# Finer hand-off of the high and low halves of K between ScalarE and VectorE, with a reordered VectorE loop body

A Trainium2 kernel in raw Bass, reviewed for correctness before it was run.

## The reference

~~~python
import numpy as np
import jax
import jax.numpy as jnp
def _softmax(x, axis=-1):
    return jax.nn.softmax(x, axis=axis)
def _gelu(x):
    return jax.nn.gelu(x, approximate=True)
def _silu(x):
    return jax.nn.silu(x)
def _sigmoid(x):
    return jax.nn.sigmoid(x)
def _layernorm(x, axis=-1, eps=1e-05):
    m = jnp.mean(x, axis=axis, keepdims=True)
    v = jnp.var(x, axis=axis, keepdims=True)
    return (x - m) / jnp.sqrt(v + eps)
def _scatter_add(tgt, idx, src, axis=0):
    return tgt.at[idx].add(src)
def _segment_sum(src, seg, n):
    return jax.ops.segment_sum(src, seg, n)
kernel_name = 'mk_lm_tower_d1_tok_ids1024_r4_1e805e'
def setup_inputs(seed: int=0):
    np.random.seed(seed)
    _w = jnp.asarray
    def _rec_inputs():
        import jax
        import jax.numpy as jnp
        _rk = jax.random.key(seed)
        x = jax.random.randint(jax.random.fold_in(_rk, 1), (64, 128), 0, 12564, jnp.int32)
        return x
    x = _rec_inputs()
    def _L0_tok_setup():
        import jax, jax.numpy as jnp
        import numpy as np
        VOCAB, EMBED_DIM, R = (50257, 256, 16)
        ALPHA = 32
        BATCH, SEQ = (8, 1024)
        key = jax.random.key(seed)
        k1, k2, k3, k4 = jax.random.split(key, 4)
        x = jax.random.randint(k1, (BATCH, SEQ), 0, VOCAB, dtype=jnp.int64)
        W = jax.random.normal(k2, (VOCAB, EMBED_DIM), dtype=jnp.float32)
        A = jax.random.normal(k3, (VOCAB, R), dtype=jnp.float32) * 0.01
        B = jax.random.normal(k4, (R, EMBED_DIM), dtype=jnp.float32)
        return {'x': x, 'W': W, 'A': A, 'B': B}
    _L0_tok_all = _L0_tok_setup()
    _L0_tok_in = {k: v for k, v in _L0_tok_all.items() if k in ('W', 'A', 'B')}
    del _L0_tok_all
    def _L0_attn_setup():
        import jax, jax.numpy as jnp
        import numpy as np
        D_MODEL = 256
        NUM_HEADS = 16
        DK = D_MODEL // NUM_HEADS
        key = jax.random.key(seed)
        kx, kq, kk, kv, ko = jax.random.split(key, 5)
        B, S = (4, 512)
        bound = float(np.sqrt(6.0 / (D_MODEL + D_MODEL)))
        uni = lambda k: jax.random.uniform(k, (D_MODEL, D_MODEL), jnp.float32, -bound, bound)
        return {'x': jax.random.normal(kx, (B, S, D_MODEL), jnp.float32), 'q_heads': uni(kq), 'k_heads': uni(kk), 'v_heads': uni(kv), 'output_proj': uni(ko)}
    _L0_attn_all = _L0_attn_setup()
    _L0_attn_in = {k: v for k, v in _L0_attn_all.items() if k in ('q_heads', 'k_heads', 'v_heads', 'output_proj')}
    del _L0_attn_all
    def _L0_ffn_setup():
        import jax, jax.numpy as jnp
        import numpy as np
        E = 16
        G = 4
        EPG = E // G
        K = 4
        TOPK_GROUP = 2
        PER_GROUP_K = K // TOPK_GROUP
        def _route(xf, router_w, correction_bias):
            S = xf.shape[0]
            logits = xf @ router_w.T
            scores = jax.nn.sigmoid(logits)
            sb = scores + correction_bias
            grp_top = jax.lax.top_k(sb.reshape(S, G, EPG), PER_GROUP_K)[0]
            group_scores = grp_top.sum(axis=-1)
            _, group_idx = jax.lax.top_k(group_scores, TOPK_GROUP)
            group_mask = jnp.zeros((S, G), sb.dtype).at[jnp.arange(S)[:, None], group_idx].set(1.0)
            score_mask = jnp.broadcast_to(group_mask[:, :, None], (S, G, EPG)).reshape(S, E)
            masked = jnp.where(score_mask > 0, sb, -jnp.inf)
            _, topk_idx = jax.lax.top_k(masked, K)
            w = jnp.take_along_axis(scores, topk_idx, axis=1)
            w = w / (w.sum(axis=-1, keepdims=True) + 1e-20)
            return (topk_idx, w, scores)
        key = jax.random.key(seed)
        ks = jax.random.split(key, 9)
        B, T, C, H, HS = (2, 256, 256, 64, 512)
        std = 0.02
        return {'x': jax.random.normal(ks[0], (B, T, C), jnp.float32), 'router_w': jax.random.normal(ks[1], (E, C), jnp.float32) * std, 'correction_bias': jnp.zeros((E,), jnp.float32), 'gate_w': jax.random.normal(ks[2], (E, C, H), jnp.float32) * std, 'up_w': jax.random.normal(ks[3], (E, C, H), jnp.float32) * std, 'down_w': jax.random.normal(ks[4], (E, H, C), jnp.float32) * std, 'shared_gate_w': jax.random.normal(ks[5], (HS, C), jnp.float32) * std, 'shared_up_w': jax.random.normal(ks[6], (HS, C), jnp.float32) * std, 'shared_down_w': jax.random.normal(ks[7], (C, HS), jnp.float32) * std}
    _L0_ffn_all = _L0_ffn_setup()
    _L0_ffn_in = {k: v for k, v in _L0_ffn_all.items() if k in ('router_w', 'correction_bias', 'gate_w', 'up_w', 'down_w', 'shared_gate_w', 'shared_up_w', 'shared_down_w')}
    del _L0_ffn_all
    return {'x': x, 'L0_tok_W': _L0_tok_in['W'], 'L0_tok_A': _L0_tok_in['A'], 'L0_tok_B': _L0_tok_in['B'], 'L0_attn_q_heads': _L0_attn_in['q_heads'], 'L0_attn_k_heads': _L0_attn_in['k_heads'], 'L0_attn_v_heads': _L0_attn_in['v_heads'], 'L0_attn_output_proj': _L0_attn_in['output_proj'], 'L0_ffn_router_w': _L0_ffn_in['router_w'], 'L0_ffn_correction_bias': _L0_ffn_in['correction_bias'], 'L0_ffn_gate_w': _L0_ffn_in['gate_w'], 'L0_ffn_up_w': _L0_ffn_in['up_w'], 'L0_ffn_down_w': _L0_ffn_in['down_w'], 'L0_ffn_shared_gate_w': _L0_ffn_in['shared_gate_w'], 'L0_ffn_shared_up_w': _L0_ffn_in['shared_up_w'], 'L0_ffn_shared_down_w': _L0_ffn_in['shared_down_w']}
def reference(x, L0_tok_W, L0_tok_A, L0_tok_B, L0_attn_q_heads, L0_attn_k_heads, L0_attn_v_heads, L0_attn_output_proj, L0_ffn_router_w, L0_ffn_correction_bias, L0_ffn_gate_w, L0_ffn_up_w, L0_ffn_down_w, L0_ffn_shared_gate_w, L0_ffn_shared_up_w, L0_ffn_shared_down_w):
    import jax
    import jax.numpy as jnp
    def _L0_tok_ref(x, W, A, B):
        import jax, jax.numpy as jnp
        import numpy as np
        VOCAB, EMBED_DIM, R = (50257, 256, 16)
        ALPHA = 32
        BATCH, SEQ = (8, 1024)
        scale = ALPHA / R
        origin_out = W[x]
        lora_out = scale * (A[x] @ B)
        return origin_out + lora_out
    def _L0_attn_ref(x, q_heads, k_heads, v_heads, output_proj):
        import jax, jax.numpy as jnp
        import numpy as np
        D_MODEL = 256
        NUM_HEADS = 16
        DK = D_MODEL // NUM_HEADS
        B, S, _ = x.shape
        def proj(W):
            return (x @ W.T).reshape(B, S, NUM_HEADS, DK).transpose(0, 2, 1, 3)
        q, k, v = (proj(q_heads), proj(k_heads), proj(v_heads))
        scale = 1.0 / jnp.sqrt(jnp.asarray(DK, x.dtype))
        scores = jnp.einsum('bhqd,bhkd->bhqk', q, k) * scale
        causal = jnp.triu(jnp.ones((S, S), bool), k=1)
        scores = jnp.where(causal, jnp.asarray(-jnp.inf, scores.dtype), scores)
        attn = jax.nn.softmax(scores, axis=-1)
        out = jnp.einsum('bhqk,bhkd->bhqd', attn, v)
        out = out.transpose(0, 2, 1, 3).reshape(B, S, D_MODEL)
        return out @ output_proj.T
    def _L0_ffn_ref(x, router_w, correction_bias, gate_w, up_w, down_w, shared_gate_w, shared_up_w, shared_down_w):
        import jax, jax.numpy as jnp
        import numpy as np
        E = 16
        G = 4
        EPG = E // G
        K = 4
        TOPK_GROUP = 2
        PER_GROUP_K = K // TOPK_GROUP
        def _route(xf, router_w, correction_bias):
            S = xf.shape[0]
            logits = xf @ router_w.T
            scores = jax.nn.sigmoid(logits)
            sb = scores + correction_bias
            grp_top = jax.lax.top_k(sb.reshape(S, G, EPG), PER_GROUP_K)[0]
            group_scores = grp_top.sum(axis=-1)
            _, group_idx = jax.lax.top_k(group_scores, TOPK_GROUP)
            group_mask = jnp.zeros((S, G), sb.dtype).at[jnp.arange(S)[:, None], group_idx].set(1.0)
            score_mask = jnp.broadcast_to(group_mask[:, :, None], (S, G, EPG)).reshape(S, E)
            masked = jnp.where(score_mask > 0, sb, -jnp.inf)
            _, topk_idx = jax.lax.top_k(masked, K)
            w = jnp.take_along_axis(scores, topk_idx, axis=1)
            w = w / (w.sum(axis=-1, keepdims=True) + 1e-20)
            return (topk_idx, w, scores)
        B, T, C = x.shape
        S = B * T
        xf = x.reshape(S, C)
        sg = xf @ shared_gate_w.T
        su = xf @ shared_up_w.T
        shared_out = jax.nn.silu(sg) * su @ shared_down_w.T
        topk_idx, w, _scores = _route(xf, router_w, correction_bias)
        combine = jnp.zeros((S, E), xf.dtype).at[jnp.arange(S)[:, None], topk_idx].add(w)
        g = jnp.einsum('sc,ech->esh', xf, gate_w)
        u = jnp.einsum('sc,ech->esh', xf, up_w)
        h = jax.nn.silu(g) * u
        hw = h * combine.T[:, :, None]
        routed = jnp.einsum('esh,ehc->sc', hw, down_w)
        return (shared_out + routed).reshape(B, T, C)
    h = _L0_tok_ref(x, L0_tok_W, L0_tok_A, L0_tok_B)
    h = h + _L0_attn_ref(_layernorm(h, axis=-1), L0_attn_q_heads, L0_attn_k_heads, L0_attn_v_heads, L0_attn_output_proj)
    h = h + _L0_ffn_ref(_layernorm(h, axis=-1), L0_ffn_router_w, L0_ffn_correction_bias, L0_ffn_gate_w, L0_ffn_up_w, L0_ffn_down_w, L0_ffn_shared_gate_w, L0_ffn_shared_up_w, L0_ffn_shared_down_w)
    return h
_drawn_inputs = setup_inputs
def setup_inputs(seed=0):
    import zlib
    import numpy as np
    out = dict(_drawn_inputs(seed))
    spreads = {'L0_ffn_correction_bias': (0.0, 0.8)}
    factors = {'L0_ffn_router_w': 8.0,
     'L0_ffn_gate_w': 8.0,
     'L0_ffn_up_w': 8.0,
     'L0_ffn_down_w': 8.0,
     'L0_ffn_shared_gate_w': 8.0,
     'L0_ffn_shared_up_w': 8.0,
     'L0_ffn_shared_down_w': 8.0}
    for name, (base, spread) in spreads.items():
        noise = np.random.default_rng([zlib.crc32(name.encode()), seed]).standard_normal(out[name].shape)
        drawn = base * np.exp(spread * noise) if base else spread * noise
        out[name] = jnp.asarray(drawn.astype(out[name].dtype))
    for name, factor in factors.items():
        out[name] = (out[name] * factor).astype(out[name].dtype)
    return out
~~~

## The kernel before

This version passed the check below.

Parts that the change does not touch are left out, as marked.

~~~python
from contextlib import ExitStack
import numpy as np
import concourse.bass as bass
from concourse import mybir
ALU = mybir.AluOpType
ACT = mybir.ActivationFunctionType
AX_X = mybir.AxisListType.X
F32 = mybir.dt.float32
F32R = mybir.dt.float32r
I32 = mybir.dt.int32
P = 128
SEQS = 64
PAIRS = SEQS // 2
D = 256
KC = D // P
HEADS = 16
DK = D // HEADS
RANK = 16
LORA_SCALE = 2.0
EPS = 1e-5
E = 16
EG = 4
HID = 16 * 64 + 512
CH = HID // P
CH_ROUTED = 16 * 64 // P
CHUNKS = tuple(range(CH_ROUTED, CH)) + tuple(range(CH_ROUTED))
SHARED = CH - CH_ROUTED
GT = 4
GROUPS = SEQS // GT
TOK = GT * P
NEVER = 3.0e38
W_COLS = 3 * CH * D
PIECE = W_COLS // PAIRS
PASSES = ((0, 0), (0, 1), (1, 0))
# ... lines 35 to 44 left out
def build(nc, idx_d, emb_d, lora_a_d, lora_b_d, attn_w_d, ffn_w_d, router_d, bias_d, ident_d, const_d, sel_d, out_d):
    with ExitStack() as whole:
        def keep(name, shape, dt=F32):
            return whole.enter_context(nc.sbuf_tensor(name, shape, dt))
# ... lines 49 to 57 left out
def attention_block(nc, ctx, h, ffn_hi, ffn_lo, ident, idx_d, emb_d, lora_a_d, lora_b_d, attn_w_d, ffn_w_d,
                    ident_d, const_d):
    def sb(name, shape, dt=F32):
        return ctx.enter_context(nc.sbuf_tensor(name, shape, dt))
    def bank(name):
        return ctx.enter_context(nc.psum_tensor(name, [P, 512], F32))
    def sem(name):
        return ctx.enter_context(nc.semaphore(name))
    mask = sb("mask", [P, P])
    parity = sb("parity", [P, 2])
    head_sel = sb("head_sel", [HEADS, KC, P])
    idx = sb("idx", [P, SEQS], I32)
# ... lines 70 to 83 left out
    qT = sb("qT", [P, 2, KC, 2 * P], F32R)
    kT = sb("kT", [P, 2, KC, 2, 2 * P], F32R)
    v_wide = sb("v_wide", [P, 2, HEADS, 2 * DK])
    probs = sb("probs", [P, HEADS, P])
# ... lines 88 to 97 left out
    attn_ps = bank("attn_ps")
    misc_ps = bank("misc_ps")
    const_in, b_in, w_in, idx_in = sem("const_in"), sem("b_in"), sem("w_in"), sem("idx_in")
    rows_in, piece_in = sem("rows_in"), sem("piece_in")
# ... lines 102 to 111 left out
    a_hi = sem("a_hi")
    exps, turn_even_out, v_out, x_hi, q_hi, k_hi = (sem("exps"), sem("turn_even_out"), sem("v_out"), sem("x_hi"),
                                                    sem("q_hi"), sem("k_hi"))
    block = ctx.enter_context(nc.Block())
    @block.sync
    def _(sp):
# ... lines 118 to 122 left out
        sp.dma_start(mask[:], const_d[:, 0:P]).then_inc(const_in, 16)
        sp.dma_start(parity[:], const_d[:, P:P + 2]).then_inc(const_in, 16)
        sp.dma_start(head_sel[:], const_d[0:HEADS, P + 2:P + 2 + KC * P].rearrange("h (c m) -> h c m", c=KC)
                     ).then_inc(const_in, 16)
# ... lines 127 to 149 left out
            pool.wait_ge(piece_hi, i + 1)
            nc.gpsimd.tensor_tensor(ffn_lo[:, at], piece[:], ffn_hi[:, at].bitcast(F32),
                                    ALU.subtract).then_inc(piece_lo, 1)
        nc.gpsimd.memset(xn[:, 0, :], 0.0).then_inc(zeros_set, 1)
        nc.gpsimd.memset(a_rows[:], 0.0).then_inc(zeros_set, 1)
        nc.gpsimd.memset(minus_half[:], -0.5).then_inc(zeros_set, 1)
        nc.gpsimd.memset(v_wide[:], 0.0).then_inc(zeros_set, 1)
        nc.gpsimd.memset(recip[:], 0.0).then_inc(zeros_set, 1)
        pool.wait_ge(zeros_set, 5)
        pool.wait_ge(idx_in, 16)
        gather(0)
        root(0)
        gather(1)
        root(1)
        gather(2)
        def body(i, roots=True, gathers=True):
            split_piece(i)
            if roots:
                root(i + 2)
            if gathers:
                gather(i + 3)
        body(0)
        with pool.Fori(1, PAIRS - 3) as i:
            body(i)
        body(PAIRS - 3, gathers=False)
        body(PAIRS - 2, roots=False, gathers=False)
        body(PAIRS - 1, roots=False, gathers=False)
    @block.tensor
    def _(pe):
        def turn_a(pair):
            pe.wait_ge(rows_in, 64 * (pair + 1))
            for s in range(2):
                mm = nc.tensor.transpose(attn_ps[:, D + s * P:D + (s + 1) * P], a_rows[:, s, :], ident[:])
            mm.then_inc(a_turned, 1)
        def lora(pair):
            pe.wait_ge(a_out, pair + 1)
            need(pe, turn_odd_out, 4 * (pair - 1))
            for s in range(2):
                for n, (a, b) in enumerate(PASSES):
                    mm = nc.tensor.matmul(turn_ps[1][:, s * D:(s + 1) * D], a_T[:, a, s * P:(s + 1) * P],
                                          lora_b[:, b], start=(n == 0), stop=(n == 2))
            mm.then_inc(lora_done, 1)
        def turn_x(pair):
            pe.wait_ge(normed, 2 * pair + 2)
            need(pe, v_out, pair)
            for s in range(2):
                for k in range(KC):
                    mm = nc.tensor.transpose(misc_ps[:, (2 * k + s) * P:(2 * k + s + 1) * P],
                                             xn[:, s, k * P:(k + 1) * P], ident[:])
            mm.then_inc(x_turned, 1)
        def project(pair, w, ps):
            for m in range(KC):
                for k in range(KC):
                    for n, (a, b) in enumerate(PASSES):
                        mm = nc.tensor.matmul(ps[:, m * D:(m + 1) * D], attn_w[:, a, w, k, m * P:(m + 1) * P],
                                              xT[:, b, k, :], start=(k == 0 and n == 0),
                                              stop=(k == KC - 1 and n == 2))
            return mm
        def project_k(pair):
            pe.wait_ge(x_hi, pair + 1)
            pe.wait_ge(x_lo, pair + 1)
            project(pair, 1, misc_ps).then_inc(k_done, 1)
        def project_q(pair):
            need(pe, turn_even_out, 4 * pair - 2)
            project(pair, 0, turn_ps[0]).then_inc(q_done, 1)
        def project_v(pair):
            pe.wait_ge(k_hi, pair + 1)
            pe.wait_ge(k_lo, pair + 1)
            for s in range(2):
                for k in range(KC):
                    for n, (a, b) in enumerate(PASSES):
                        mm = nc.tensor.matmul(misc_ps[:, s * D:(s + 1) * D], xT[:, a, k, s * P:(s + 1) * P],
                                              attn_w[:, b, 2, k, :], start=(k == 0 and n == 0),
                                              stop=(k == KC - 1 and n == 2))
            mm.then_inc(v_done, 1)
        def scores(n, s, half):
            groups = (2 * half, 2 * half + 1)
            for g in groups:
                need(pe, masked, 4 * n - 3 + g)
            for c in range(KC):
                for t, (a, b) in enumerate(PASSES):
                    for g in groups:
                        r = 32 * g
                        mm = nc.tensor.matmul(
                            scores_ps[g][:, c * 2 * P:(c + 1) * 2 * P].rearrange("p (e k) -> p e k", e=2),
                            qT[r:r + 32, a, c, s * P:(s + 1) * P], kT[r:r + 32, b, c, :, s * P:(s + 1) * P],
                            start=(t == 0), stop=(t == 2))
                        if c == KC - 1 and t == 2:
                            mm.then_inc(scores_done, 1)
        def turn_probs(n, g):
            pe.wait_ge(exps, 4 * n + g + 1)
            for j in range(4):
                mm = nc.tensor.transpose(turn_ps[g % 2][:, j * P:(j + 1) * P], probs[:, 4 * g + j, :], ident[:])
            mm.then_inc(turned, 1)
        def turn_recip(n):
            pe.wait_ge(recip_done, n + 1)
            need(pe, added, n)
            nc.tensor.transpose(attn_ps[:, D:D + P], recip[:], ident[:]).then_inc(recip_turned, 1)
        def attend(n, s):
            pe.wait_ge(recip_T_out, n + 1)
            pe.wait_ge(turn_even_out, 2 * n + 2)
            pe.wait_ge(turn_odd_out, 2 * n + 2)
            for c in range(KC):
                nc.tensor.matmul(attn_ps[:, D + c * P:D + (c + 1) * P], head_sel[:, c, :], recip_T[:],
                                 start=True, stop=True)
            for c in range(KC):
                for e in range(2):
                    for g in range(4):
                        mm = nc.tensor.matmul(attn_ps[32 * g:32 * g + 32, c * P:(c + 1) * P],
                                              v_wide[:, s, 8 * c + 2 * g + e, :], probs_T[:, slot(g, c, e), :],
                                              start=(e == 0), stop=(e == 1))
            mm.then_inc(attn_done, 1)
        def project_out(n):
            pe.wait_ge(attn_lo, n + 1)
            for c in range(KC):
                for t, (a, b) in enumerate(PASSES):
                    mm = nc.tensor.matmul(attn_ps[:, 0:D], attn_r[:, a, c * P:(c + 1) * P], attn_w[:, b, 3, c, :],
                                          start=(c == 0 and t == 0), stop=(c == KC - 1 and t == 2))
            mm.then_inc(out_done, 1)
        def qk_read(pair):
            pe.wait_ge(q_hi, pair + 1)
            pe.wait_ge(q_lo, pair + 1)
            pe.wait_ge(k_hi, pair + 1)
            pe.wait_ge(k_lo, pair + 1)
        pe.wait_ge(const_in, 64)
        pe.wait_ge(zeros_set, 5)
        turn_a(0)
        pe.wait_ge(b_scaled, 2)
        lora(0)
        turn_x(0)
        pe.wait_ge(a_out, 1)
        turn_a(1)
        pe.wait_ge(w_hi, 1)
        pe.wait_ge(w_lo, 1)
        project_k(0)
        project_q(0)
        pe.wait_ge(embedded, 2)
        lora(1)
        project_v(0)
        qk_read(0)
        scores(0, 0, 0)
        scores(0, 0, 1)
        def body(i, first=False, following=True, after=True):
            a, b, before = 2 * i, 2 * i + 1, 2 * i - 1
            need(pe, turn_even_out, 4 * i)
            turn_probs(a, 0)
            if following:
                pe.wait_ge(embedded, 2 * i + 4)
            else:
                pe.wait_ge(turn_odd_out, 4 * i)
            turn_probs(a, 1)
            scores(b, 1, 0)
            if not first:
                project_out(before)
            if following:
                turn_x(i + 1)
            pe.wait_ge(turn_even_out, 2 * a + 1)
            turn_probs(a, 2)
            pe.wait_ge(turn_odd_out, 2 * a + 1)
            turn_probs(a, 3)
            if following:
                project_k(i + 1)
            if first:
                pe.wait_ge(a_out, 2)
            turn_recip(a)
            scores(b, 1, 1)
            if following:
                project_q(i + 1)
            attend(a, 0)
            if following:
                pe.wait_ge(q_hi, i + 2)
                pe.wait_ge(q_lo, i + 2)
            else:
                pe.wait_ge(turn_even_out, 2 * a + 2)
            turn_probs(b, 0)
            pe.wait_ge(turn_odd_out, 2 * a + 2)
            turn_probs(b, 1)
            if following:
                qk_read(i + 1)
                scores(b + 1, 0, 0)
            if after:
                pe.wait_ge(attn_normed, a + 1)
                turn_a(i + 2)
            project_out(a)
            if following:
                project_v(i + 1)
            pe.wait_ge(turn_even_out, 2 * b + 1)
            turn_probs(b, 2)
            pe.wait_ge(turn_odd_out, 2 * b + 1)
# ... lines 339 to 354 left out
    def _(dve):
        def mask_scores(n, *groups):
            for g in groups:
                need_before(dve, w_lo, 1, (scores_done, 4 * n + g + 1), (turned, 4 * n - 3 + g))
                for j in range(4):
                    last = nc.vector.tensor_tensor_reduce(
                        probs[:, 4 * g + j, :], scores_ps[g][:, j * P:(j + 1) * P], mask[:], 1.0, NEVER,
                        ALU.add, ALU.min, neg_max[:, 4 * g + j:4 * g + j + 1])
                last.then_inc(masked, 1)
        def invert_sums(n):
            dve.wait_ge(exps, 4 * n + 4)
# ... lines 366 to 370 left out
            nc.vector.tensor_copy(recip_T[:], attn_ps[0:HEADS, D:D + P]).then_inc(recip_T_out, 1)
        def norm_attention(n):
            dve.wait_ge(attn_done, n + 1)
            nc.vector.tensor_copy(recip_rows[:], attn_ps[:, D:2 * D]).then_inc(recip_rows_out, 1)
            dve.wait_ge(recip_rows_out, n + 1)
            nc.vector.tensor_tensor(attn[:], attn_ps[:, 0:D], recip_rows[:], ALU.mult).then_inc(attn_normed, 1)
            dve.wait_ge(attn_normed, n + 1)
            need(dve, out_done, n)
            nc.vector.tensor_copy(attn_r[:, 0, :], attn[:]).then_inc(attn_hi, 1)
            dve.wait_ge(attn_hi, n + 1)
            nc.vector.tensor_tensor(attn_r[:, 1, :], attn[:], attn_r[:, 0, :].bitcast(F32),
                                    ALU.subtract).then_inc(attn_lo, 1)
        def low_a(pair):
            dve.wait_ge(a_hi, pair + 1)
            need(dve, lora_done, pair)
            nc.vector.tensor_tensor(a_T[:, 1], attn_ps[:, D:D + 2 * P], a_T[:, 0].bitcast(F32),
                                    ALU.subtract).then_inc(a_out, 1)
        def embed(pair):
            dve.wait_ge(lora_done, pair + 1)
            dve.wait_ge(rows_in, 64 * (pair + 1))
            for s in range(2):
                n = 2 * pair + s
                nc.vector.tensor_tensor(h[:, n, :], turn_ps[1][:, s * D:(s + 1) * D], emb_rows[:, s, :],
                                        ALU.add).then_inc(embedded, 1)
            for s in range(2):
                n = 2 * pair + s
                need_before(dve, w_lo, 1, (embedded, n + 1))
                nc.vector.bn_stats(stats[:, s, :], h[:, n, :]).then_inc(stats_done, 1)
        def average(pair):
            for s in range(2):
                n = 2 * pair + s
                need_before(dve, w_lo, 1, (stats_done, n + 1))
                nc.vector.bn_aggr(mean_var[:, s, :], stats[:, s, :]).then_inc(mv_done, 1)
            dve.wait_ge(mv_done, 2 * pair + 2)
            need(dve, rstd_ready, pair)
            nc.vector.tensor_scalar(var_eps[:], mean_var[:, :, 1], EPS, None, ALU.add).then_inc(eps_added, 1)
        def norm(pair):
            dve.wait_ge(rstd_ready, pair + 1)
            need(dve, x_turned, pair)
            for s in range(2):
                n = 2 * pair + s
                nc.vector.tensor_scalar(xn[:, s, :], h[:, n, :], mean_var[:, s, 0:1], rstd[:, s:s + 1],
                                        ALU.subtract, ALU.mult).then_inc(normed, 1)
        def add_attention(n):
            dve.wait_ge(out_done, n + 1)
            nc.vector.tensor_tensor(h[:, n, :], attn_ps[:, 0:D], h[:, n, :], ALU.add).then_inc(added, 1)
        def copy_turned(n, g):
            dve.wait_ge(turned, 4 * n + g + 1)
            need(dve, attn_done, n)
            nc.vector.tensor_copy(probs_T[:, 4 * g:4 * g + 4, :],
                                  turn_ps[1][:].rearrange("p (j q) -> p j q", j=4)).then_inc(turn_odd_out, 1)
        def low_x(pair):
            dve.wait_ge(x_turned, pair + 1)
            dve.wait_ge(x_hi, pair + 1)
            need(dve, v_done, pair)
            nc.vector.tensor_tensor(xT[:, 1].rearrange("p k n -> p (k n)"), misc_ps[:],
                                    xT[:, 0].rearrange("p k n -> p (k n)").bitcast(F32),
                                    ALU.subtract).then_inc(x_lo, 1)
        def low_q(pair):
            need(dve, scores_done, 8 * pair)
            dve.wait_ge(q_hi, pair + 1)
            nc.vector.scalar_tensor_tensor(out=qT[:, 1], in0=turn_ps[0][:].rearrange("p (c n) -> p c n", c=KC),
                                           scalar=-DK ** -0.5, in1=qT[:, 0].bitcast(F32), op0=ALU.mult,
                                           op1=ALU.subtract).then_inc(q_lo, 1)
        def low_k(pair):
            need(dve, scores_done, 8 * pair)
            dve.wait_ge(k_hi, pair + 1)
            for e in range(2):
                last = nc.vector.scalar_tensor_tensor(
                    out=kT[:, 1, :, e, :], in0=misc_ps[:].rearrange("p (c n) -> p c n", c=KC),
                    scalar=parity[:, e:e + 1], in1=kT[:, 0, :, e, :].bitcast(F32), op0=ALU.mult, op1=ALU.subtract)
            last.then_inc(k_lo, 1)
        dve.wait_ge(b_in, 16)
        dve.wait_ge(zeros_set, 1)
        nc.vector.tensor_scalar(lora_b[:, 0], xn[:, 0, :], LORA_SCALE, None, ALU.mult).then_inc(b_scaled, 1)
        dve.wait_ge(b_scaled, 1)
        nc.vector.scalar_tensor_tensor(out=lora_b[:, 1], in0=xn[:, 0, :], scalar=LORA_SCALE,
                                       in1=lora_b[:, 0].bitcast(F32), op0=ALU.mult,
                                       op1=ALU.subtract).then_inc(b_scaled, 1)
        dve.wait_ge(w_hi, 1)
        nc.vector.tensor_tensor(attn_w[:, 1].rearrange("p w k n -> p (w k n)"), probs[:].rearrange("p a b -> p (a b)"),
                                attn_w[:, 0].rearrange("p w k n -> p (w k n)").bitcast(F32),
                                ALU.subtract).then_inc(w_lo, 1)
        dve.wait_ge(const_in, 64)
        dve.wait_ge(zeros_set, 5)
        dve.wait_ge(w_lo, 1)
        low_a(0)
        embed(0)
        average(0)
        norm(0)
        low_x(0)
        low_a(1)
        low_k(0)
        low_q(0)
        embed(1)
        average(1)
        norm(1)
        mask_scores(0, 0, 1, 2, 3)
        def body(i, first=False, following=True, after=True):
            a, b, before = 2 * i, 2 * i + 1, 2 * i - 1
            copy_turned(a, 1)
            if following:
                low_x(i + 1)
            mask_scores(b, 0)
            if not first:
                add_attention(before)
            invert_sums(a)
            mask_scores(b, 1)
            copy_turned(a, 3)
            turn_recip(a)
            mask_scores(b, 2, 3)
            if following:
                low_q(i + 1)
                low_k(i + 1)
            norm_attention(a)
            copy_turned(b, 1)
            if following:
                mask_scores(b + 1, 0, 1)
            if after:
                low_a(i + 2)
            add_attention(a)
            invert_sums(b)
            copy_turned(b, 3)
            turn_recip(b)
            if following:
                mask_scores(b + 1, 2)
            if after:
                embed(i + 2)
                average(i + 2)
            norm_attention(b)
            if after:
                norm(i + 2)
            if following:
                mask_scores(b + 1, 3)
        body(0, first=True)
        with dve.Fori(1, PAIRS - 2) as i:
            body(i)
        body(PAIRS - 2, after=False)
        body(PAIRS - 1, following=False, after=False)
        add_attention(SEQS - 1)
    @block.scalar
    def _(act):
        def exponents(n, g):
            act.wait_ge(masked, 4 * n + g + 1)
            if g == 0:
                need(act, recip_done, n)
            for j in range(4 * g, 4 * g + 4):
                last = nc.scalar.activation(probs[:, j, :], probs[:, j, :], ACT.Exp, bias=neg_max[:, j:j + 1],
                                            scale=-1.0, accum_out=sums[:, j:j + 1])
            last.then_inc(exps, 1)
        def copy_turned(n, g):
            act.wait_ge(turned, 4 * n + g + 1)
            need(act, attn_done, n)
            nc.scalar.activation(probs_T[:, 4 * g:4 * g + 4, :], turn_ps[0][:].rearrange("p (j q) -> p j q", j=4),
                                 ACT.Copy).then_inc(turn_even_out, 1)
        def widen_v(pair, s):
            act.wait_ge(v_done, pair + 1)
            need(act, attn_done, 2 * pair - 1 + s)
            for e in range(2):
                last = nc.scalar.activation(
                    v_wide[:, s].rearrange("p (j e) w -> p j e w", e=2)[:, :, e, e * DK:(e + 1) * DK],
                    misc_ps[:, s * D:(s + 1) * D].rearrange("p (x e w) -> p x e w", e=2, w=DK)[:, :, e, :], ACT.Copy)
            if s == 1:
                last.then_inc(v_out, 1)
        def high_a(pair, out_before):
            act.wait_ge(a_turned, pair + 1)
            need(act, out_done, out_before)
            need(act, lora_done, pair)
            nc.scalar.activation(a_T[:, 0], attn_ps[:, D:D + 2 * P], ACT.Copy).then_inc(a_hi, 1)
        def high_x(pair):
            act.wait_ge(x_turned, pair + 1)
            need(act, v_done, pair)
            nc.scalar.activation(xT[:, 0].rearrange("p k n -> p (k n)"), misc_ps[:], ACT.Copy).then_inc(x_hi, 1)
        def high_q(pair):
            act.wait_ge(q_done, pair + 1)
            need(act, scores_done, 8 * pair)
            nc.scalar.activation(qT[:, 0], turn_ps[0][:].rearrange("p (c n) -> p c n", c=KC), ACT.Copy,
                                 scale=-DK ** -0.5).then_inc(q_hi, 1)
        def high_k(pair):
            act.wait_ge(k_done, pair + 1)
            need(act, scores_done, 8 * pair)
            for e in range(2):
                last = nc.scalar.activation(kT[:, 0, :, e, :], misc_ps[:].rearrange("p (c n) -> p c n", c=KC),
                                            ACT.Copy, scale=parity[:, e:e + 1])
            last.then_inc(k_hi, 1)
        high_a(0, 0)
        act.wait_ge(w_in, 16)
        nc.scalar.activation(attn_w[:, 0].rearrange("p w k n -> p (w k n)"), probs[:].rearrange("p a b -> p (a b)"),
                             ACT.Copy).then_inc(w_hi, 1)
        act.wait_ge(const_in, 64)
        act.wait_ge(zeros_set, 5)
        high_x(0)
        high_a(1, 0)
        high_k(0)
        high_q(0)
        widen_v(0, 0)
        widen_v(0, 1)
        exponents(0, 0)
        exponents(0, 1)
        def body(i, following=True, after=True):
            a, b = 2 * i, 2 * i + 1
            copy_turned(a, 0)
            exponents(a, 2)
            exponents(a, 3)
            if following:
                high_x(i + 1)
            copy_turned(a, 2)
            exponents(b, 0)
            if following:
                high_k(i + 1)
                high_q(i + 1)
            exponents(b, 1)
            copy_turned(b, 0)
            exponents(b, 2)
            exponents(b, 3)
            if after:
                high_a(i + 2, a + 1)
            copy_turned(b, 2)
            if following:
                exponents(b + 1, 0)
                widen_v(i + 1, 0)
                exponents(b + 1, 1)
                widen_v(i + 1, 1)
        body(0)
        with act.Fori(1, PAIRS - 2) as i:
            body(i)
        body(PAIRS - 2, after=False)
        body(PAIRS - 1, following=False, after=False)
def expert_block(nc, ctx, h, ffn_hi, ffn_lo, ident, router_d, bias_d, sel_d, out_d):
    def sb(name, shape, dt=F32):
        return ctx.enter_context(nc.sbuf_tensor(name, shape, dt))
    def bank(name):
        return ctx.enter_context(nc.psum_tensor(name, [P, 512], F32))
    def sem(name):
        return ctx.enter_context(nc.semaphore(name))
    parts = [w[:].rearrange("p (t n) -> p t n", t=3) for w in (ffn_hi, ffn_lo)]
    gate_w = [w[:, 0, :].rearrange("p (k n) -> p k n", k=KC) for w in parts]
    up_w = [w[:, 1, :].rearrange("p (k n) -> p k n", k=KC) for w in parts]
    down_w = [w[:, 2, :].rearrange("p (c n) -> p c n", c=CH) for w in parts]
    router_raw = sb("router_raw", [P, KC, P])
    router_w = sb("router_w", [P, 2, KC, P], F32R)
    expert_sel_raw = sb("expert_sel_raw", [2 * E, CH_ROUTED, P])
    expert_sel = sb("expert_sel", [2 * E, CH_ROUTED, P], F32R)
    bias = sb("bias", [P, E])
    earlier = sb("earlier", [P, E, E])
    minus_half = sb("minus_half2", [P, GT])
    stats = sb("stats2", [P, GT, 6])
    mean_var = sb("mean_var2", [P, GT, 2])
    var_eps = sb("var_eps2", [P, GT])
    rstd = sb("rstd2", [P, GT])
    xn = sb("xn2", [P, GT, D])
# ... lines 622 to 649 left out
    out_ps = [bank(f"out_ps{k}") for k in range(2)]
    misc_ps = bank("misc_ps2")
    const_in, stored = sem("const2_in"), sem("stored")
    zeros_set, rstd_ready = sem("zeros2_set"), sem("rstd2_ready")
# ... lines 654 to 687 left out
    def _(pe):
        def turn_x(g, k):
# ... lines 690 to 695 left out
            for t in range(GT):
                mm = nc.tensor.transpose(misc_ps[:, t * P:(t + 1) * P], xn[:, t, k * P:(k + 1) * P], ident[:])
            mm.then_inc(x_turned, 1)
        def logits(g, parity):
            pe.wait_ge(x_hi, 2 * g + 2)
            pe.wait_ge(x_lo, 2 * g + 2)
            for k in range(KC):
                for n, (a, b) in enumerate(PASSES):
                    mm = nc.tensor.matmul(misc_ps[:], router_w[:, a, k, :], xT[:, parity, b, k, :],
                                          start=(k == 0 and n == 0), stop=(k == KC - 1 and n == 2))
            mm.then_inc(logits_done, 1)
        def turn_scores(g):
            need_before(pe, zeros_set, 4, (scored, g + 1))
            for t in range(GT):
                mm = nc.tensor.transpose(misc_ps[:, t * E:(t + 1) * E], score_T[:, t * P:(t + 1) * P],
                                         ident[0:E, 0:E])
            mm.then_inc(score_turned, 1)
        def turn_combine(g):
            pe.wait_ge(combined, g + 1)
            pe.wait_ge(score_out, g + 1)
            for t in range(GT):
                mm = nc.tensor.transpose(misc_ps[:, t * P:(t + 1) * P], combine_r[:, t, :], ident[:])
            mm.then_inc(combine_turned, 1)
        def spread(g, c):
# ... lines 720 to 722 left out
            nc.tensor.matmul(combine_ps[:], expert_sel[:, c, :], combine_T[:], start=True,
                             stop=True).then_inc(spread_done, 1)
        def up_or_gate(g, parity, c, w, ps):
            for k in range(KC):
                for n, (a, b) in enumerate(PASSES):
                    mm = nc.tensor.matmul(ps[:], w[a][:, k, c * P:(c + 1) * P], xT[:, parity, b, k, :],
                                          start=(k == 0 and n == 0), stop=(k == KC - 1 and n == 2))
            return mm
        def down(g, p):
# ... lines 732 to 742 left out
            mm.then_inc(down_done, 1)
        def experts(g, parity, first=False, routes=True):
            for p, c in enumerate(CHUNKS):
                need(pe, silu_done, CH * g + p - 1)
                up_or_gate(g, parity, c, gate_w, gate_ps[p % 2]).then_inc(gate_done, 1)
                if c < CH_ROUTED:
                    spread(g, c)
                need(pe, hid_done, CH * g + p - 1)
                up_or_gate(g, parity, c, up_w, up_ps[p % 2]).then_inc(up_done, 1)
                if routes and p in (2, 3):
                    turn_x(g + 1, p - 2)
                if routes and p == 4:
                    logits(g + 1, 1 - parity)
                if routes and p == 5:
                    turn_scores(g + 1)
# ... lines 758 to 778 left out
    def _(dve):
        STEPS = 18 + 4 * GT
        def measure_rows(g):
            for t in range(GT):
                last = nc.vector.bn_stats(stats[:, t, :], h[:, GT * g + t, :])
            last.then_inc(step, 1)
        def average_rows(g):
            need_before(dve, zeros_set, 4, (step, STEPS * g + 1))
            for t in range(GT):
                last = nc.vector.bn_aggr(mean_var[:, t, :], stats[:, t, :])
            last.then_inc(step, 1)
            dve.wait_ge(step, STEPS * g + 2)
            nc.vector.tensor_scalar(var_eps[:], mean_var[:, :, 1], EPS, None, ALU.add).then_inc(eps_added, 1)
        def norm_rows(g):
            dve.wait_ge(rstd_ready, g + 1)
            need(dve, x_turned, 2 * g)
            for t in range(GT):
                last = nc.vector.tensor_scalar(xn[:, t, :], h[:, GT * g + t, :], mean_var[:, t, 0:1],
                                               rstd[:, t:t + 1], ALU.subtract, ALU.mult)
            last.then_inc(normed, 1)
        def low_x(g, parity, k):
            dve.wait_ge(x_turned, 2 * g + k + 1)
            dve.wait_ge(x_hi, 2 * g + k + 1)
            nc.vector.tensor_tensor(xT[:, parity, 1, k, :], misc_ps[:], xT[:, parity, 0, k, :].bitcast(F32),
                                    ALU.subtract).then_inc(x_lo, 1)
        def steps_from(g, first):
            done = [first]
            def then(last):
                done[0] += 1
                last.then_inc(step, 1)
                dve.wait_ge(step, STEPS * g + done[0])
            return then
        def score_groups(g):
            tt = nc.vector.tensor_tensor
            dve.wait_ge(score_turned, g + 1)
            nc.vector.tensor_copy(score[:], misc_ps[:, 0:GT * E].rearrange("p (t e) -> p t e", t=GT)
                                  ).then_inc(score_out, 1)
            dve.wait_ge(score_out, g + 1)
# ... lines 817 to 820 left out
            for d in (1, 2, 3):
                last = tt(pair_sums[:, :, :, at:at + 4 - d], b4[:, :, :, 0:4 - d], b4[:, :, :, d:4], ALU.add)
                at += 4 - d
            then(last)
            then(nc.vector.tensor_reduce(group_score[:], pair_sums[:], AX_X, ALU.max))
        def rank_groups(g):
# ... lines 827 to 900 left out
        def finish(g):
            dve.wait_ge(down_done, CH * g + CH)
            for k in range(2):
                rows = h[:, bass.ds(GT * g + 2 * k, 2), :]
                nc.vector.tensor_tensor(rows, out_ps[k][:].rearrange("p (t d) -> p t d", t=2), rows,
                                        ALU.add).then_inc(y_done, 1)
        def experts(g, parity, first=False, routes=True):
            for p in range(CH):
                hidden(g, p)
# ... lines 910 to 925 left out
                if routes:
                    if p == 1:
                        norm_rows(g + 1)
                    if p in (2, 3):
                        low_x(g + 1, 1 - parity, p - 2)
                    if p == 5:
                        rank_groups(g + 1)
# ... lines 933 to 961 left out
    def _(act):
        def high_x(g, parity, k):
            act.wait_ge(x_turned, 2 * g + k + 1)
            need(act, up_done, CH * (g - 1))
            nc.scalar.activation(xT[:, parity, 0, k, :], misc_ps[:], ACT.Copy).then_inc(x_hi, 1)
        def score_rows(g):
            act.wait_ge(logits_done, g + 1)
            nc.scalar.activation(score_T[:], misc_ps[0:E, :], ACT.Sigmoid).then_inc(scored, 1)
        def copy_combine(g):
            act.wait_ge(combine_turned, g + 1)
            need(act, spread_done, CH_ROUTED * g)
            nc.scalar.activation(combine_T[:], misc_ps[0:2 * E, :], ACT.Copy).then_inc(combine_T_out, 1)
        def gated(g, p):
            act.wait_ge(gate_done, CH * g + p + 1)
            need(act, hid_done, CH * g + p - 1)
            nc.scalar.activation(silu[:, p % 2, :], gate_ps[p % 2][:], ACT.Silu).then_inc(silu_done, 1)
        def high_hidden(g, p):
            act.wait_ge(hid_done, CH * g + p + 1)
            need(act, down_done, CH * g + p - 1)
            nc.scalar.activation(hid_hi[:, p % 2, :], hid[:, p % 2, :], ACT.Copy).then_inc(hid_hi_done, 1)
        def experts(g, parity, first=False, routes=True):
            for p in range(CH):
                gated(g, p)
# ... lines 985 to 987 left out
                if routes and p in (2, 3):
                    high_x(g + 1, 1 - parity, p - 2)
                if routes and p == 4:
                    score_rows(g + 1)
        act.wait_ge(const_in, 48)
        nc.scalar.activation(router_w[:, 0], router_raw[:], ACT.Copy).then_inc(consts_cast, 1)
        nc.scalar.activation(expert_sel[:], expert_sel_raw[:], ACT.Copy).then_inc(consts_cast, 1)
        high_x(0, 0, 0)
        high_x(0, 0, 1)
# ... lines 997 to 1003 left out
def kernel(x, L0_tok_W, L0_tok_A, L0_tok_B, L0_attn_q_heads, L0_attn_k_heads, L0_attn_v_heads, L0_attn_output_proj,
# ... lines 1005 to 1047 left out
    args = [nc.dram_tensor(f"in_{name}", a.shape, mybir.dt.from_np(a.dtype), kind="ExternalInput").ap()
            for name, a in arrays.items()]
    out = nc.dram_tensor("out", (SEQS * P, D), F32, kind="ExternalOutput").ap()
# ... lines 1051 to 1054 left out
~~~

## The change

K is split into a float32r high part, written by ScalarE, and a low remainder, written by VectorE, once for each of two head parities. `high_k` now signals `k_hi` after each parity, so that `low_k` can start on the first parity while ScalarE still works on the second. The VectorE body takes `low_k` ahead of `low_q`, in the order in which ScalarE produces them, and puts both before the last score group's masking. The waits in `project_v` and `qk_read` move to the new count of two per pair.

~~~diff
--- before.py
+++ after.py
@@ -212,9 +212,9 @@
         def project_q(pair):
             need(pe, turn_even_out, 4 * pair - 2)
             project(pair, 0, turn_ps[0]).then_inc(q_done, 1)
         def project_v(pair):
-            pe.wait_ge(k_hi, pair + 1)
+            pe.wait_ge(k_hi, 2 * pair + 2)
             pe.wait_ge(k_lo, pair + 1)
             for s in range(2):
                 for k in range(KC):
                     for n, (a, b) in enumerate(PASSES):
@@ -268,9 +268,9 @@
             mm.then_inc(out_done, 1)
         def qk_read(pair):
             pe.wait_ge(q_hi, pair + 1)
             pe.wait_ge(q_lo, pair + 1)
-            pe.wait_ge(k_hi, pair + 1)
+            pe.wait_ge(k_hi, 2 * pair + 2)
             pe.wait_ge(k_lo, pair + 1)
         pe.wait_ge(const_in, 64)
         pe.wait_ge(zeros_set, 5)
         turn_a(0)
@@ -433,10 +433,10 @@
                                            scalar=-DK ** -0.5, in1=qT[:, 0].bitcast(F32), op0=ALU.mult,
                                            op1=ALU.subtract).then_inc(q_lo, 1)
         def low_k(pair):
             need(dve, scores_done, 8 * pair)
-            dve.wait_ge(k_hi, pair + 1)
             for e in range(2):
+                dve.wait_ge(k_hi, 2 * pair + e + 1)
                 last = nc.vector.scalar_tensor_tensor(
                     out=kT[:, 1, :, e, :], in0=misc_ps[:].rearrange("p (c n) -> p c n", c=KC),
                     scalar=parity[:, e:e + 1], in1=kT[:, 0, :, e, :].bitcast(F32), op0=ALU.mult, op1=ALU.subtract)
             last.then_inc(k_lo, 1)
@@ -477,12 +477,13 @@
             invert_sums(a)
             mask_scores(b, 1)
             copy_turned(a, 3)
             turn_recip(a)
-            mask_scores(b, 2, 3)
-            if following:
+            mask_scores(b, 2)
+            if following:
+                low_k(i + 1)
                 low_q(i + 1)
-                low_k(i + 1)
+            mask_scores(b, 3)
             norm_attention(a)
             copy_turned(b, 1)
             if following:
                 mask_scores(b + 1, 0, 1)
@@ -549,11 +550,10 @@
         def high_k(pair):
             act.wait_ge(k_done, pair + 1)
             need(act, scores_done, 8 * pair)
             for e in range(2):
-                last = nc.scalar.activation(kT[:, 0, :, e, :], misc_ps[:].rearrange("p (c n) -> p c n", c=KC),
-                                            ACT.Copy, scale=parity[:, e:e + 1])
-            last.then_inc(k_hi, 1)
+                nc.scalar.activation(kT[:, 0, :, e, :], misc_ps[:].rearrange("p (c n) -> p c n", c=KC),
+                                     ACT.Copy, scale=parity[:, e:e + 1]).then_inc(k_hi, 1)
         high_a(0, 0)
         act.wait_ge(w_in, 16)
         nc.scalar.activation(attn_w[:, 0].rearrange("p w k n -> p (w k n)"), probs[:].rearrange("p a b -> p (a b)"),
                              ACT.Copy).then_inc(w_hi, 1)
~~~

## The check

The check is the build for the chip, then a run in the instruction-level simulator with its race detector on. The run must end, and the outputs must be finite and agree with the reference within bounds. The ways it can end:

A. it passes
B. a data race: two accesses to the same memory (SBUF, PSUM or DRAM) that nothing orders, a PSUM bank conflict among them
C. a semaphore race: a wait that different increments can meet, or an increment or clear that is not ordered with a wait and can change what the wait sees
D. deadlock or hang: instructions wait on each other for ever, whether the build finds the cycle, the simulator stops, or the run times out
E. NaN or inf turns up in an output or on the way
F. wrong values: finite, but they differ from the reference by more than the check allows
G. a read of memory that was never written or still holds another tile's data, or an access out of bounds
H. the build refuses the kernel: no space, an operand or instruction that the hardware rules do not allow, or a check of the builder such as low-precision accumulation
I. the chip stops the program with an error

## The review, before the run

**Counts on `k_hi`.** `high_k` now increments twice per pair, so pair p ends at 2p+2. `project_v` and `qk_read` wait for `2 * pair + 2`, and `low_k` waits for `2 * pair + e + 1`. For pair 0 the values are 1, 2 and 2; for pair 31 they are 63, 64 and 64. Both increments come from one in-order engine. `embedded` and `normed` already use the same pattern of two increments per pair, so no semaphore race is visible. No other use of `k_hi` is shown.

**Deadlock from the new VectorE order.** `low_k(i+1)` needs `scores_done` at 8i+8, hence `scores(b, 1, 1)`. That needs `masked` at 4b, which `mask_scores(a, 3)` supplied earlier.
- `high_k(i+1)` sits behind `exponents(b, 0)`. That needs `mask_scores(b, 0)` and `invert_sums(a)`, both earlier on VectorE.
- `project_k(i+1)` needs `x_lo`, and `low_x` is earlier.
- PE's `turn_recip(a)` needs `added` at a, which `add_attention(before)` gives.
- `project_q(i+1)` needs `turn_even_out` at 4i+2, which `copy_turned(a, 2)` meets ahead of `high_k`.

None of these waits for the delayed `mask_scores(b, 3)`. PE's `turn_probs(b, 0)` needs `q_lo`, which is now issued before that mask. No cycle.

**Delayed mask.** `mask_scores(b, 3)` still waits for `scores_done` 4b+4 and `turned` 4b. The next scores into `scores_ps[3]` still wait for `masked`. Groups are masked in the order 0 to 3, so the counts keep their meaning.

**kT reuse.** Both writers wait for `scores_done` at `8 * pair`, so the previous pair's matmuls have read kT. VectorE's e=0 reads `kT[:, 0, :, 0, :]` while ScalarE may be writing `kT[:, 0, :, 1, :]`. The elements are disjoint: per partition, e=0 covers 0–255 and 512–767, and e=1 covers 256–511 and 768–1023. Their bounding ranges interleave, so this is safe only if footprints are compared exactly.

**misc_ps against PE.** `project_v` overwrites the bank only after both high parts and `k_lo`. `project_k` still waits for `x_hi` and `x_lo`. Safe.

**misc_ps between ScalarE and VectorE: the least trusted place.** Each iteration of `high_k` reads the whole bank, `misc_ps[:].rearrange("p (c n) -> p c n", c=KC)`, on 128 partitions. Each iteration of `low_k` reads the same 512 columns.

Before the change, `k_hi` fired only after the second activation, so VectorE's first read followed both ScalarE reads. Now `dve.wait_ge(k_hi, 2 * pair + e + 1)` with e=0 passes after the first activation. Nothing then orders ScalarE's e=1 read against VectorE's e=0 read.

The overlap can occur at pair 0. ScalarE issues e=1 straight after e=0, with no wait between, while VectorE may already be parked at `low_k(0)` after `low_a(1)`. `low_k` and `high_k` meet again for every later pair.

The Trainium skill's page on PSUM states that two different engines must not access one bank in the same 32-partition quadrant at once. It includes ScalarE-read with VectorE-read, and says colliding readers mostly get wrong data. Here all four quadrants coincide.

The other hi/lo pairs keep the bank serial: `low_x` waits for the only `x_hi`, `low_q` for the only `q_hi`, and `low_a` for `a_hi`. `high_a` even waits for `out_done`, which keeps PE's writes to other columns of `attn_ps` from overlapping its read. The doubt left is whether the detector reports a pair of reads.

**Shapes, dtypes, numerics.** Operands and arithmetic are unchanged. `parity` is loaded before the `const_in` wait on both engines. No new uninitialised read, space need or operand form.

Chances: A 25%, B 67%, C 2%, D 2%, E 0.5%, F 1.5%, G 0.5%, H 0.5%, I 1%.

Forecast: B

## The result

The version failed with a data race.

~~~text
PsumBankConflict: PSUM bank conflict (core 0): DVE READ(misc_ps) and the earlier Activation READ(misc_ps) both use PSUM bank 7, partitions 0-31, and nothing orders them: the earlier instruction is Activation instruction #6 and engine DVE is only synchronized with Activation instructions through #5. Two engines may not access one 2048-byte PSUM bank within the same 32-partition quadrant at the same time, reads included and whether or not their bytes overlap (here partitions 0-127 on Activation and 0-127 on DVE): the bank is one single-ported RAM per partition and the hardware does not arbitrate. On trn2 the NEFF runs to completion and NRT reports TRAINIUM_NC_ERROR_TYPE_PSUM_COLLISION (NRT_EXEC_COMPLETED_WITH_ERR, code 1004), a colliding read can return corrupted data and a colliding Activation or DVE write is mostly dropped; measured for every pairing of a PE write, an Activation read or write and a DVE read or write in one block, clean across quadrants and across banks. Order the two with a semaphore wait, or put them on different banks. (neuron-cc's scheduler fences such pairs, in a pass concourse does not run; Tile serializes the accesses to each PSUM bank.)
Prior Instruction I-1890 : ACT Activation out=[dt.float32r@kT_set+256:[[2048, 128], [512, 2], [1, 256]]] in=[dt.float32@misc_ps_set:[[512, 128], [1, 512]], 0, dt.float32@parity_set+1:[[2, 128], [1, 1]], 0] func=ActivationFunctionType.Copy  update:S[k_hi]++1
Current Instruction I-1261 : DVE TensorScalarPtr wait:S[k_hi]>=1 out=[dt.float32r@kT_set+1024:[[2048, 128], [512, 2], [1, 256]]] in=[dt.float32@misc_ps_set:[[512, 128], [1, 512]], dt.float32@parity_set:[[2, 128], [1, 1]], dt.float32@kT_set:[[2048, 128], [512, 2], [1, 256]]] op0=AluOpType.mult reverse0=False op1=AluOpType.subtract reverse1=False apply_transpose=False is_tensor_scalar_addr=False is_scalar_tensor_tensor=True is_tensor_tensor_scan=False negate_second_output=False 
~~~

## The repair

A later version passed the same check. Against the failing version:

~~~diff
--- before.py
+++ after.py
@@ -207,19 +207,19 @@
             return mm
         def project_k(pair):
             pe.wait_ge(x_hi, pair + 1)
             pe.wait_ge(x_lo, pair + 1)
             project(pair, 1, misc_ps).then_inc(k_done, 1)
         def project_q(pair):
             need(pe, turn_even_out, 4 * pair - 2)
             project(pair, 0, turn_ps[0]).then_inc(q_done, 1)
         def project_v(pair):
-            pe.wait_ge(k_hi, 2 * pair + 2)
+            pe.wait_ge(k_hi, pair + 1)
             pe.wait_ge(k_lo, pair + 1)
             for s in range(2):
                 for k in range(KC):
                     for n, (a, b) in enumerate(PASSES):
                         mm = nc.tensor.matmul(misc_ps[:, s * D:(s + 1) * D], xT[:, a, k, s * P:(s + 1) * P],
                                               attn_w[:, b, 2, k, :], start=(k == 0 and n == 0),
                                               stop=(k == KC - 1 and n == 2))
             mm.then_inc(v_done, 1)
         def scores(n, s, half):
@@ -263,19 +263,19 @@
             pe.wait_ge(attn_lo, n + 1)
             for c in range(KC):
                 for t, (a, b) in enumerate(PASSES):
                     mm = nc.tensor.matmul(attn_ps[:, 0:D], attn_r[:, a, c * P:(c + 1) * P], attn_w[:, b, 3, c, :],
                                           start=(c == 0 and t == 0), stop=(c == KC - 1 and t == 2))
             mm.then_inc(out_done, 1)
         def qk_read(pair):
             pe.wait_ge(q_hi, pair + 1)
             pe.wait_ge(q_lo, pair + 1)
-            pe.wait_ge(k_hi, 2 * pair + 2)
+            pe.wait_ge(k_hi, pair + 1)
             pe.wait_ge(k_lo, pair + 1)
         pe.wait_ge(const_in, 64)
         pe.wait_ge(zeros_set, 5)
         turn_a(0)
         pe.wait_ge(b_scaled, 2)
         lora(0)
         turn_x(0)
         pe.wait_ge(a_out, 1)
         turn_a(1)
@@ -293,28 +293,28 @@
             a, b, before = 2 * i, 2 * i + 1, 2 * i - 1
             need(pe, turn_even_out, 4 * i)
             turn_probs(a, 0)
             if following:
                 pe.wait_ge(embedded, 2 * i + 4)
             else:
                 pe.wait_ge(turn_odd_out, 4 * i)
             turn_probs(a, 1)
             scores(b, 1, 0)
+            if following:
+                turn_x(i + 1)
             if not first:
                 project_out(before)
-            if following:
-                turn_x(i + 1)
             pe.wait_ge(turn_even_out, 2 * a + 1)
             turn_probs(a, 2)
+            if following:
+                project_k(i + 1)
             pe.wait_ge(turn_odd_out, 2 * a + 1)
             turn_probs(a, 3)
-            if following:
-                project_k(i + 1)
             if first:
                 pe.wait_ge(a_out, 2)
             turn_recip(a)
             scores(b, 1, 1)
             if following:
                 project_q(i + 1)
             attend(a, 0)
             if following:
                 pe.wait_ge(q_hi, i + 2)
@@ -428,20 +428,20 @@
                                     ALU.subtract).then_inc(x_lo, 1)
         def low_q(pair):
             need(dve, scores_done, 8 * pair)
             dve.wait_ge(q_hi, pair + 1)
             nc.vector.scalar_tensor_tensor(out=qT[:, 1], in0=turn_ps[0][:].rearrange("p (c n) -> p c n", c=KC),
                                            scalar=-DK ** -0.5, in1=qT[:, 0].bitcast(F32), op0=ALU.mult,
                                            op1=ALU.subtract).then_inc(q_lo, 1)
         def low_k(pair):
             need(dve, scores_done, 8 * pair)
+            dve.wait_ge(k_hi, pair + 1)
             for e in range(2):
-                dve.wait_ge(k_hi, 2 * pair + e + 1)
                 last = nc.vector.scalar_tensor_tensor(
                     out=kT[:, 1, :, e, :], in0=misc_ps[:].rearrange("p (c n) -> p c n", c=KC),
                     scalar=parity[:, e:e + 1], in1=kT[:, 0, :, e, :].bitcast(F32), op0=ALU.mult, op1=ALU.subtract)
             last.then_inc(k_lo, 1)
         dve.wait_ge(b_in, 16)
         dve.wait_ge(zeros_set, 1)
         nc.vector.tensor_scalar(lora_b[:, 0], xn[:, 0, :], LORA_SCALE, None, ALU.mult).then_inc(b_scaled, 1)
         dve.wait_ge(b_scaled, 1)
         nc.vector.scalar_tensor_tensor(out=lora_b[:, 1], in0=xn[:, 0, :], scalar=LORA_SCALE,
@@ -545,41 +545,42 @@
         def high_q(pair):
             act.wait_ge(q_done, pair + 1)
             need(act, scores_done, 8 * pair)
             nc.scalar.activation(qT[:, 0], turn_ps[0][:].rearrange("p (c n) -> p c n", c=KC), ACT.Copy,
                                  scale=-DK ** -0.5).then_inc(q_hi, 1)
         def high_k(pair):
             act.wait_ge(k_done, pair + 1)
             need(act, scores_done, 8 * pair)
             for e in range(2):
-                nc.scalar.activation(kT[:, 0, :, e, :], misc_ps[:].rearrange("p (c n) -> p c n", c=KC),
-                                     ACT.Copy, scale=parity[:, e:e + 1]).then_inc(k_hi, 1)
+                last = nc.scalar.activation(kT[:, 0, :, e, :], misc_ps[:].rearrange("p (c n) -> p c n", c=KC),
+                                            ACT.Copy, scale=parity[:, e:e + 1])
+            last.then_inc(k_hi, 1)
         high_a(0, 0)
         act.wait_ge(w_in, 16)
         nc.scalar.activation(attn_w[:, 0].rearrange("p w k n -> p (w k n)"), probs[:].rearrange("p a b -> p (a b)"),
                              ACT.Copy).then_inc(w_hi, 1)
         act.wait_ge(const_in, 64)
         act.wait_ge(zeros_set, 5)
         high_x(0)
         high_a(1, 0)
         high_k(0)
         high_q(0)
         widen_v(0, 0)
         widen_v(0, 1)
         exponents(0, 0)
         exponents(0, 1)
         def body(i, following=True, after=True):
             a, b = 2 * i, 2 * i + 1
             copy_turned(a, 0)
             exponents(a, 2)
+            if following:
+                high_x(i + 1)
             exponents(a, 3)
-            if following:
-                high_x(i + 1)
             copy_turned(a, 2)
             exponents(b, 0)
             if following:
                 high_k(i + 1)
                 high_q(i + 1)
             exponents(b, 1)
             copy_turned(b, 0)
             exponents(b, 2)
             exponents(b, 3)
~~~

## Which parts matter

Each of these was run through the same check:

- the repair without its part at lines 302 to 311 (from `if not first:`) of the failing version: passed the check
- the repair without its part at lines 574 to 577 (from `exponents(a, 3)`) of the failing version: passed the check
- only the part of the repair at lines 554 to 555 (from `nc.scalar.activation(kT[:, 0, :, e, :], misc_ps[:].rearrange("p (c n) `) of the failing version: deadlocked ("DeadlockException: Deadlock detected! / simulate(): machine quiescent with 22 timeline(s) still parked — deadlock: /   core 0 I-117: parked on SemWait { wait: SyncWait { sync_type: semaphore, id: 137, ant_name: Some("eps_added"), wait_mode: sem_ge_imm, wait_value: Some(2), wait_reg: None }, receive_overhead_ns: 35 }")
- the repair without its part at lines 216 to 216 (from `pe.wait_ge(k_hi, 2 * pair + 2)`) of the failing version: deadlocked ("DeadlockException: Deadlock detected! / simulate(): machine quiescent with 28 timeline(s) still parked — deadlock: /   core 0 I-1290: parked on SemWait { wait: SyncWait { sync_type: semaphore, id: 114, ant_name: Some("scores_done"), wait_mode: sem_ge_imm, wait_value: Some(1), wait_reg: None }, receive_overhead_ns: 7 }")
- the repair without its part at lines 272 to 272 (from `pe.wait_ge(k_hi, 2 * pair + 2)`) of the failing version: deadlocked ("DeadlockException: Deadlock detected! / simulate(): machine quiescent with 28 timeline(s) still parked — deadlock: /   core 0 I-1290: parked on SemWait { wait: SyncWait { sync_type: semaphore, id: 114, ant_name: Some("scores_done"), wait_mode: sem_ge_imm, wait_value: Some(1), wait_reg: None }, receive_overhead_ns: 7 }")
- the repair without its part at lines 437 to 438 (from `for e in range(2):`) of the failing version: deadlocked ("DeadlockException: Deadlock detected! / simulate(): machine quiescent with 46 timeline(s) still parked — deadlock: /   core 0 I-117: parked on SemWait { wait: SyncWait { sync_type: semaphore, id: 137, ant_name: Some("eps_added"), wait_mode: sem_ge_imm, wait_value: Some(2), wait_reg: None }, receive_overhead_ns: 35 }")

## Why

**The fault.** `high_k` reads the whole of `misc_ps` twice on ScalarE, once for each `e`. `low_k` reads the same 512 columns twice on VectorE. The change attaches `.then_inc(k_hi, 1)` to each activation and puts `dve.wait_ge(k_hi, 2 * pair + e + 1)` inside VectorE's loop. For `e` = 0 that wait passes once the first activation is done. Nothing then orders VectorE's first read against ScalarE's second.

**The message, counted out.** The VectorE instruction carries `wait:S[k_hi]>=1`, which is 2·0+0+1, so it is `low_k(0)` with `e` = 0. Its output at `kT_set+1024` is the low half, `e` = 0. The Activation instruction writes `kT_set+256`, the high half with `e` = 1, so it is the second activation of `high_k(0)`.

In code order ScalarE issues `high_a(0)`, the `attn_w` copy, `high_x(0)`, `high_a(1)`, then `high_k(0)` as instructions 5 and 6. That fits "only synchronized with Activation instructions through #5". Both read bank 7 on partitions 0-127. Their kT elements are disjoint, and the message does not concern kT.

**What removes it.** The repair puts the single increment back on the second activation and the single `dve.wait_ge(k_hi, pair + 1)` ahead of VectorE's loop. Both VectorE reads then follow both ScalarE reads. That is real ordering, so it cures the conflict. The waits in `project_v` and `qk_read` must return to `pair + 1` because `k_hi` again counts once per pair. Every run that took some of these four places without the others deadlocked; no run left out lines 554 to 555 alone:

- Only lines 554 to 555, or the repair without lines 437 to 438: `k_hi` is 1 after `high_k(0)`. VectorE's `e` = 1 in `low_k(0)` waits for 2, so `k_lo` never rises. On ScalarE, `widen_v(0, 0)` stands before `high_k(1)` and waits for `project_v(0)`, which waits for `k_lo`. `average(1)`, which brings `eps_added` to 2, stands after `low_k(0)` on VectorE; this fits the reported waiter.
- Repair without line 216: PE parks in `project_v(0)` on `k_hi` 2. The next increment is in `high_k(1)`, which stands after `widen_v(0, 0)` on ScalarE, and that waits for `v_done` from `project_v(0)`.
- Repair without line 272: PE parks in `qk_read(0)`, which stands before `scores(0, 0, 0)`. On ScalarE `high_k(1)` stands after `exponents(0, 0)`, which waits for `masked`, and VectorE's `mask_scores(0, 0, 1, 2, 3)` waits for those scores. The reported wait on `scores_done` 1 fits.

**What has nothing to do with it.** The PE moves of `turn_x` and `project_k` (lines 302 to 311) and ScalarE's earlier `high_x` (lines 574 to 577): the repair passed without either part, tried one at a time. VectorE's new order, with `low_k` before `low_q` and the later `mask_scores(b, 3)`, remains in the version that passed, so it is not the fault.

**A smaller repair, not run.** Keep two increments per pair and the other waits at `2 * pair + 2`, and let `low_k` wait once, before its loop, for `2 * pair + 2`.

**Not settled.** The run stopped at the first conflict. Later pairs have the same missing order by the code, but no run shows a report for them. Nor does any run show whether the interleaved kT ranges alone would have been reported.

## On a chip

Yes, where the two reads overlap in time: the Trainium skill's PSUM page reports that a ScalarE read and a VectorE read of one bank and quadrant collide, that the run ends with status 1004, and that colliding readers mostly get wrong data. Nothing shown measures whether the reads overlap in this kernel, but the code lets VectorE's first read start while ScalarE's second is still running.

## The review in hindsight

The review was right, in both letter and place. The deciding step was to ask what bank each side touches rather than what bytes of kT: "Nothing then orders ScalarE's e=1 read against VectorE's e=0 read." It named pair 0 as a place where this happens, and the tool reported exactly that pair of instructions.

Comparing with the old wait, which covered both activations, showed that the coarse semaphore had also been guarding the bank. The clearance of the new VectorE order for deadlock agrees with the runs, since the passing version keeps that order, though no passing run with that order lacks both the PE and the ScalarE moves of the repair at once. The doubt it left open on this bank, whether the detector reports a pair of reads, is settled by the message: "reads included and whether or not their bytes overlap". No real flaw.

## What to carry to other kernels

When one semaphore increment is split into several so that a consumer can start sooner, ask what else the single increment was ordering. If producer and consumer run on different engines and both read one PSUM bank in the same quadrant, each of the consumer's reads there must be ordered against each of the producer's, even though both only read and their outputs are disjoint. When the number of increments per trip changes, every wait on that semaphore must be recounted: each run of a partial repair here that left producer and waits on different counts deadlocked.
